# A change to a kernel

A Trainium2 kernel in raw Bass. Each change is traced through the code before it is run; then its result is given, and at the end why.

## The inputs

From the reference program:

~~~python
kernel_name = 'mk_decoder_preln_d1_seqx_r8_4acd30'
~~~

The reference program's inputs, by name, type and shape:

~~~text
x: float32 [32, 56, 256]
ctx_2048: float32 [32, 1500, 256]
mask_BxS2_ik0: int32 [32, 1500]
L0_attn_gamma: float32 [256]
L0_attn_Wq: float32 [256, 2048]
L0_attn_Wkv: float32 [256, 256]
L0_attn_Wo: float32 [2048, 256]
L0_xattn_Wq: float32 [256, 256]
L0_xattn_bq: float32 [256]
L0_xattn_Wk: float32 [256, 256]
L0_xattn_bk: float32 [256]
L0_xattn_Wv: float32 [256, 256]
L0_xattn_bv: float32 [256]
L0_xattn_Wo: float32 [256, 256]
L0_xattn_bo: float32 [256]
L0_xattn_ln_gamma: float32 [256]
L0_xattn_ln_beta: float32 [256]
L0_xattn_residual_scale: float32 []
L0_ffn_gate_w: float32 [1024, 256]
L0_ffn_gate_b: float32 [1024]
L0_ffn_val_w: float32 [1024, 256]
L0_ffn_val_b: float32 [1024]
L0_ffn_out_w: float32 [256, 1024]
L0_ffn_out_b: float32 [256]
~~~

## The kernel

This version passes the check below. Parts that the changes do not touch are left out, as marked.

~~~python
from contextlib import ExitStack
import numpy as np
import concourse.bass as bass
from concourse import mybir
from concourse.alu_op_type import AluOpType as ALU
F32 = mybir.dt.float32
F32R = mybir.dt.float32r
BF16 = mybir.dt.bfloat16
I32 = mybir.dt.int32
ACT = mybir.ActivationFunctionType
X = mybir.AxisListType.X
P = 128
BATCH, S, D = 32, 56, 256
T_CTX = 1500
DC = D // P
ROWS = 2 * S
PAIRS = BATCH // 2
AH, DH = 16, 128
XH, HD = 16, 16
HG, HJ = 4, 4
# ... lines 21 to 30 stand in the diff
BC = T_CTX // CHUNK
BT = T_CTX // TILE
PC = 2 * BC
PT = 2 * BT
QW = DC * HE * S
NT = PT // 2
BN = BT // 2
GATES = (7, 8)
SWAP = [HD + n % HD for n in range(2 * HD)]
VW = 2 * HD
ROUND = 12582912.0
LIMIT_LO, LIMIT_HI = float(np.exp(-50.0)), float(np.exp(50.0))
def wait_apart(eng, sem, value, open_sem):
    if not isinstance(value, int):
        value = eng.to_reg(value)
    eng.wait_ge(open_sem, 1)
    eng.wait_ge(sem, value)
class Chain:
    def __init__(self, eng, sem, base=0):
        self.eng, self.sem, self.base, self.n = eng, sem, base, 0
    def inc(self, ins):
        self.n += 1
        ins.then_inc(self.sem, 1)
    def value(self):
        return self.base + self.n
    def wait(self):
        self.eng.wait_ge(self.sem, self.value())
    def __call__(self, ins):
        self.inc(ins)
        self.wait()
def block_a(nc, dram, keep):
    rows, queries, gate_q, val_q, out_q, w_scale = keep
    ctx = ExitStack()
    with ctx:
        def sb(name, shape, dt=F32):
            return ctx.enter_context(nc.sbuf_tensor(name, shape, dt))
        def sem(name):
            return ctx.enter_context(nc.semaphore(name))
        w_q = sb("w_q", [P, DC, AH * DH])
        w_kv = sb("w_kv", [P, DC, 2 * DH])
        w_o = sb("w_o", [P, AH, D])
        w_xq = sb("w_xq", [P, DC, D])
        b_xq = sb("b_xq", [P, DC])
# ... lines 74 to 129 stand in the diff
        masked_ready = sem("masked_ready")
        exp_ready = sem("exp_ready")
        probs_ready_a = sem("probs_ready_a")
        probs_turned = sem("probs_turned")
# ... lines 134 to 159 stand in the diff
                c = src.shape[0] // P
                sp.dma_start(w_raw[:, :].rearrange("p (c n) -> p c n", c=c), src.rearrange(how, p=P))\
                  .then_inc(raw_in[n], 16)
# ... lines 163 to 387 stand in the diff
    with ctx:
        def sb(name, shape, dt=F32):
            return ctx.enter_context(nc.sbuf_tensor(name, shape, dt))
        def sem(name):
            return ctx.enter_context(nc.semaphore(name))
        raw = [sb(f"raw{n}", [P, DC, CHUNK]) for n in range(3)]
        high = [sb(f"high{n}", [P, DC, CHUNK], F32R) for n in range(2)]
        low = [sb(f"low{n}", [P, DC, CHUNK], F32R) for n in range(2)]
        w_f = sb("w_f", [P, 2, DC, D])
# ... lines 397 to 405 left out
        exps = [sb(f"exps{n}", [TILE, 2, HR, QW]) for n in range(2)]
        sums = sb("sums_b", [P, 2, HG, S])
# ... lines 408 to 418 left out
        stats = sb("stats_b", [ROWS, 6])
        moments = sb("moments_b", [ROWS, 2])
        var_eps = sb("var_eps_b", [ROWS, 1])
        rstd = sb("rstd_b", [ROWS, 1])
        minus_half = sb("minus_half_b", [ROWS, 1])
# ... lines 424 to 426 left out
        xq = sb("xq", [ROWS, D], BF16)
# ... lines 428 to 438 left out
        score_ps = ctx.enter_context(nc.psum_tensor("score_ps", [P, HR, 512], F32))
        proj_ps = [ctx.enter_context(nc.psum_tensor(f"proj_ps{n}", [P, 512], F32)) for n in range(2)]
# ... lines 441 to 465 left out
        var_ready = sem("var_ready_b")
        rstd_ready = sem("rstd_ready_b")
        xq_ready = sem("xq_ready_b")
# ... lines 469 to 495 left out
        def _(sp):
# ... lines 497 to 499 left out
            sp.dma_start(w_f[:, 0, :, :], SMALL_B[0][1]).then_inc(small_b, 16)
            sp.dma_start(w_f[:, 1, :, :], SMALL_B[1][1]).then_inc(small_b, 16)
            sp.dma_start(mask_i[:, :, :], dram["mask"]).then_inc(mask_in, 16)
            for c in range(3):
                load(c, 0, c)
            for to, of in SMALL_B[2:]:
                sp.dma_start(to, of).then_inc(small_b, 16)
            sp.wait_ge(setup_p, 3)
            for to, of in HEADS_B:
                sp.dma_start(to, of).then_inc(small_b, 16)
            def store(p):
                sp.wait_ge(out_ready, p + 1)
                sp.dma_start(out[p * ROWS:(p + 1) * ROWS, :], y_out[:, :]).then_inc(out_stored, 16)
            def body(i, first, last):
                for c in range(PC):
                    if last and c >= 3:
                        break
                    sp.wait_ge(low_ready, DC * (PC * i + c + 1))
# ... lines 518 to 525 left out
            sp.wait_ge(out_stored, 16 * PAIRS)
        @block.gpsimd
        def _(pool):
            nc.gpsimd.memset(minus_half[:, :], -0.5).then_inc(setup_p, 1)
# ... lines 530 to 535 left out
            def split_low(x, ring, load_n, r):
                for k in range(DC):
                    pool.wait_ge(high_ready, DC * x + k + 1)
                    pool.wait_ge(ctx_in[ring], 16 * load_n)
                    nc.gpsimd.tensor_tensor(low[r][:, k, :], raw[ring][:, k, :], high[r][:, k, :].bitcast(F32),
                                            ALU.subtract).then_inc(low_ready, 1)
            def spread_queries(n, r):
                for k in range(DC):
                    nc.gpsimd.tensor_tensor(
                        spread[r][:, k, :, :],
                        queries[:, k, n * S:(n + 1) * S].unsqueeze(1).to_broadcast([P, HE, S]),
                        head_of[:, :].unsqueeze(2).to_broadcast([P, HE, S]), ALU.mult).then_inc(spread_ready, 1)
# ... lines 548 to 683 left out
                def quantise(k, src, dst):
                    chain(nc.vector.tensor_reduce(amax[:, k:k + 1], src, X, ALU.max, apply_absolute_value=True))
                    chain(nc.vector.tensor_scalar(amax[:, k:k + 1], amax[:, k:k + 1], 1e-5, None, ALU.max))
                    chain(nc.vector.reciprocal(quant[:, k:k + 1], amax[:, k:k + 1]))
                    chain(nc.vector.tensor_scalar(quant[:, k:k + 1], quant[:, k:k + 1], 127.0, None, ALU.mult))
                    chain(nc.vector.tensor_scalar(src, src, quant[:, k:k + 1], ROUND, ALU.mult, ALU.add))
                    for n in ((0, 1) if k == 0 else (2,)):
                        chain.inc(nc.vector.tensor_scalar(dequant[:, n:n + 1], amax[:, k:k + 1], 1.0 / 127.0,
                                                          w_scale[0:ROWS, n:n + 1], ALU.mult, ALU.mult))
                    nc.vector.tensor_scalar(dst, src, -ROUND, None, ALU.add).then_inc(xq_ready if k == 0 else hq_ready, 1)
# ... lines 694 to 773 left out
        def _(pe):
# ... lines 775 to 834 left out
            def side(p, n, ready, value):
                if n:
                    pe.wait_ge(side_read, SIDES * p + n)
                pe.wait_ge(ready, value)
# ... lines 839 to 845 left out
                def turn_rows():
                    side(p, 1, xq_ready, p + 1)
                    for c in range(DC):
                        ins = nc.tensor.transpose(side_ps[:, c * ROWS // 2:(c + 1) * ROWS // 2].bitcast(BF16),
                                                  xq[:, c * P:(c + 1) * P], ident_h[0:ROWS, 0:ROWS])
                    ins.then_inc(side_ready, 1)
# ... lines 852 to 899 left out
def build(nc, dram, out):
    ctx = ExitStack()
    with ctx:
        def sb(name, shape, dt=F32):
            return ctx.enter_context(nc.sbuf_tensor(name, shape, dt))
        keep = (sb("rows", [ROWS, PAIRS, D]), sb("queries", [P, DC, BATCH * S]), sb("gate_q", [P, DC, HID], BF16),
                sb("val_q", [P, DC, HID], BF16), sb("out_q", [P, HID // P, D], BF16), sb("w_scale", [P, 3]))
        block_a(nc, dram, keep)
        block_b(nc, dram, out, keep)
def constants():
    inv_freq = (1.0 / np.float32(10000.0) ** (np.arange(0, DH, 2, dtype=np.float32) / np.float32(DH))).astype(np.float32)
# ... lines 911 to 917 stand in the diff
        "c_cos": np.concatenate([cos, cos], 0),
        "c_sin": np.concatenate([-sin, sin], 0),
        "c_causal": np.where(np.arange(S)[None, :] > pos[:, None], np.float32(-3e38), np.float32(0)).astype(np.float32),
        "c_head_of": (row[:, None] // HD % HE == np.arange(HE)[None, :]).astype(np.float32),
    }
def kernel(x, ctx_2048, mask_BxS2_ik0, L0_attn_gamma, L0_attn_Wq, L0_attn_Wkv, L0_attn_Wo, L0_xattn_Wq, L0_xattn_bq,
           L0_xattn_Wk, L0_xattn_bk, L0_xattn_Wv, L0_xattn_bv, L0_xattn_Wo, L0_xattn_bo, L0_xattn_ln_gamma,
           L0_xattn_ln_beta, L0_xattn_residual_scale, L0_ffn_gate_w, L0_ffn_gate_b, L0_ffn_val_w, L0_ffn_val_b,
           L0_ffn_out_w, L0_ffn_out_b):
# ... lines 927 to 945 left out
    dram = {name: nc.dram_tensor(f"in_{name}", v.shape, mybir.dt.from_np(v.dtype), kind="ExternalInput").ap()
# ... lines 947 to 951 left out
~~~

## The check

Each version is built for the chip and then run in the instruction-level simulator with its race detector on. The run must end, and the outputs must be finite and agree with the reference within bounds. A version can fail by a data race, a semaphore race, a deadlock, NaN or inf, wrong values, a read of memory that it has not written, or a refusal by the build. The simulator fills memory that was never written with NaN and refuses most reads of bytes that still belong to an earlier tile.

## Change 1, to the kernel above

~~~diff
--- before.py
+++ after.py
@@ -21,10 +21,14 @@
 HR, HE = 4, 2
 HID = 4 * D
 EPS = 1e-5
-GROUP = 8
+GROUP = 4
 GROUPS = BATCH // GROUP
 GP = GROUP // 2
 GR = GROUP * S
+AU = AH // 2
+SP = 64
+RING = 3
+TOTALS = (3, 7, 11)
 TILE = 125
 CHUNK = 500
 CT = CHUNK // TILE
@@ -74,56 +78,65 @@
         gamma = sb("gamma", [P, DC])
         cos = sb("cos", [P, S])
         sin = sb("sin", [P, S])
-        causal = sb("causal", [ROWS, S])
+        causal = sb("causal", [P, S])
         ident = sb("ident_a", [P, P])
         ones = sb("ones_a", [P, P])
         w_raw = sb("w_raw", [P, DC * HID])
         w_sum = sb("w_sum", [P, 3])
         w_inv = sb("w_inv", [P, 3])
-        stats = sb("stats", [ROWS, GP, 6])
-        moments = sb("moments", [ROWS, GP, 2])
-        var_eps = sb("var_eps", [ROWS, GP])
-        rstd = sb("rstd", [ROWS, GP])
-        minus_half = sb("minus_half", [ROWS, GP])
+        stats = sb("stats", [ROWS, PAIRS, 6])
+        moments = sb("moments", [ROWS, PAIRS, 2])
+        var_eps = sb("var_eps", [ROWS, PAIRS])
+        rstd = sb("rstd", [ROWS, PAIRS])
+        stats2 = sb("stats2", [ROWS, PAIRS, 6])
+        moments2 = sb("moments2", [ROWS, PAIRS, 2])
+        var_eps2 = sb("var_eps2", [ROWS, PAIRS])
+        rstd2 = sb("rstd2", [ROWS, PAIRS])
+        minus_half = sb("minus_half", [ROWS, PAIRS])
         normed = [sb(f"normed{n}", [ROWS, GP, D]) for n in range(2)]
-        xnT = sb("xnT", [P, DC, GR])
-        swapped = sb("swapped", [P, 2, GR])
-        by_cos = sb("by_cos", [P, 2, GR])
-        by_sin = sb("by_sin", [P, 2, GR])
-        keyT = sb("keyT", [P, GR])
-        qT = sb("qT", [P, AH // 2, GROUP, 2, S])
-        values = sb("values", [S, GROUP, DH])
-        masked = sb("masked", [ROWS, 2, AH // 2, S])
-        maxima = sb("maxima", [ROWS, 2, AH // 2])
-        probs = sb("probs", [ROWS, 2, AH // 2, S])
-        sums = sb("sums", [ROWS, 2, AH // 2])
-        probsT = sb("probsT", [S, AH // 2 * ROWS])
-        outT = sb("outT", [P, AH, GR])
-        banks = [ctx.enter_context(nc.psum_tensor(f"a_bank{i}", [P, 512], F32)) for i in range(8)]
-        proj_ps = banks[0:2]
-        score_ps = banks[2:4]
-        turn_ps = banks[4:6]
-        out_ps = banks[6:8]
-        x_in = sem("x_in")
+        normed2 = sb("normed2", [ROWS, D])
+        xnT = [sb(f"xnT{n}", [P, DC, GROUP, SP]) for n in range(2)]
+        xn2T = sb("xn2T", [P, DC, ROWS])
+        swapped = [sb(f"swapped{n}", [P, 2 * GR]) for n in range(4)]
+        by_cos = [sb(f"by_cos{n}", [P, 2 * GR]) for n in range(2)]
+        by_sin = [sb(f"by_sin{n}", [P, 2 * GR]) for n in range(2)]
+        keyT = [sb(f"keyT{n}", [P, GROUP, S]) for n in range(2)]
+        values = [sb(f"values{n}", [P, GP, DH]) for n in range(2)]
+        qT = [sb(f"qT{n}", [P, AU, GROUP, 2, SP]) for n in range(2)]
+        masked = sb("masked", [P, AU, 2, S])
+        maxima = sb("maxima", [P, AU, 2])
+        probs = sb("probs", [P, AU, 2, SP])
+        sums = sb("sums", [P, AU, 2])
+        probsT = [sb(f"probsT{n}", [P, AU // 2, 2, S]) for n in range(2)]
+        outT = [sb(f"outT{n}", [P, AH, ROWS]) for n in range(2)]
+        unit_ps = [ctx.enter_context(nc.psum_tensor(f"unit_ps{n}", [P, 512], F32)) for n in range(RING)]
+        score_ps = ctx.enter_context(nc.psum_tensor("a_score_ps", [P, 2, 512], F32))
+        turn_ps = ctx.enter_context(nc.psum_tensor("turn_ps", [P, AU // 2, P], F32))
+        out_ps = ctx.enter_context(nc.psum_tensor("out_ps", [P, 2, 512], F32))
+        x_in = [sem(f"x_in{n}") for n in range(2)]
         small_in = sem("small_in")
         small2_in = sem("small2_in")
-        wq_in = sem("wq_in")
+        wkv_in = sem("wkv_in")
+        wq_in = [sem(f"wq_in{n}") for n in range(4)]
         wo_in = sem("wo_in")
         raw_in = [sem(f"raw_in{n}") for n in range(3)]
+        pads_set = sem("pads_set")
+        ones_set = sem("ones_set")
+        step_a = sem("step_a")
+        w_sums = sem("w_sums")
         raw_used = sem("raw_used")
-        ones_set = sem("ones_set")
-        w_sums = sem("w_sums")
-        w_total = sem("w_total")
-        step_a = sem("step_a")
         var_ready = sem("var_ready")
         rstd_ready = sem("rstd_ready")
         normed_ready = sem("normed_ready")
-        turned = sem("turned")
+        var2_ready = sem("var2_ready")
+        rstd2_ready = sem("rstd2_ready")
+        normed2_ready = sem("normed2_ready")
+        unit_filled = sem("unit_filled")
+        unit_free = [sem(f"unit_free{n}") for n in range(RING)]
         xnT_ready = sem("xnT_ready")
-        proj_ready = sem("proj_ready")
+        xn2T_ready = sem("xn2T_ready")
         swap_ready = sem("swap_ready")
         rot_ready = sem("rot_ready")
-        v_ps_ready = sem("v_ps_ready")
         v_ready = sem("v_ready")
         scores_done = sem("scores_done")
         scores_read = sem("scores_read")
@@ -134,26 +147,53 @@
         probsT_ready = sem("probsT_ready")
         pv_done = sem("pv_done")
         outT_ready = sem("outT_ready")
-        y_done = sem("y_done")
-        y_read = sem("y_read")
-        xq_done = sem("xq_done")
         xq_ready = sem("xq_ready")
         SMALL = 5
         SMALL2 = 2
         W = [(dram["ffn_gate_wT"], "(c p) n -> p c n", gate_q), (dram["ffn_val_wT"], "(c p) n -> p c n", val_q),
              (dram["ffn_out_wT"], "(c p) n -> p c n", out_q)]
+        units = [("norm", 0), ("kv", 0)] + [("q", 0, u) for u in range(AU)] + [("norm", 1), ("kv", 1)]
+        for p in range(PAIRS):
+            g, j = divmod(p, GP)
+            more = [("q", g + 1, AU // 2 * j + k) for k in range(AU // 2)] if g + 1 < GROUPS else []
+            units += more[0:1]
+            if p >= 2:
+                units += [("xq", p - 2)]
+            if j and g + 2 < GROUPS:
+                units += [("norm", g + 2)]
+            units += more[1:2]
+            if p in TOTALS:
+                units += [("total", TOTALS.index(p))]
+            if p:
+                units += [("y", p - 1)]
+            units += more[2:4]
+            if p:
+                units += [("norm2", p - 1)]
+            if j and g + 2 < GROUPS:
+                units += [("kv", g + 2)]
+        units += [("xq", PAIRS - 2), ("y", PAIRS - 1), ("norm2", PAIRS - 1), ("xq", PAIRS - 1)]
+        UNIT = {name: n for n, name in enumerate(units)}
+        ROT = {name: n for n, name in enumerate([name for name in units if name[0] in ("kv", "q")])}
+        def bank(name):
+            return unit_ps[UNIT[name] % RING]
+        def free(name):
+            return unit_free[UNIT[name] % RING]
         block = ctx.enter_context(nc.Block())
         @block.sync
         def _(sp):
-            sp.dma_start(rows[:, :, :], dram["x"].rearrange("(n r) d -> r n d", r=ROWS)).then_inc(x_in, 16)
-            for to, of in ((ident, dram["c_ident"]), (cos, dram["c_cos"]), (sin, dram["c_sin"]),
-                           (causal, dram["c_causal"]), (gamma, dram["attn_gamma"])):
+            x = dram["x"].rearrange("(n r) d -> r n d", r=ROWS)
+            w = dram["attn_Wq"].rearrange("(c p) n -> p c n", p=P)
+            sp.dma_start(rows[:, 0:GP, :], x[:, 0:GP, :]).then_inc(x_in[0], 16)
+            for to, of in ((ident, dram["c_ident"]), (gamma, dram["attn_gamma"]), (cos, dram["c_cos"]), (sin, dram["c_sin"]),
+                           (causal, dram["c_causal"])):
                 sp.dma_start(to[:, :], of).then_inc(small_in, 16)
-            sp.dma_start(w_kv[:, :, :], dram["attn_Wkv"].rearrange("(c p) n -> p c n", p=P)).then_inc(wq_in, 16)
-            sp.dma_start(w_q[:, :, :], dram["attn_Wq"].rearrange("(c p) n -> p c n", p=P)).then_inc(wq_in, 16)
+            sp.dma_start(w_kv[:, :, :], dram["attn_Wkv"].rearrange("(c p) n -> p c n", p=P)).then_inc(wkv_in, 16)
+            for n in range(4):
+                sp.dma_start(w_q[:, :, 512 * n:512 * n + 512], w[:, :, 512 * n:512 * n + 512]).then_inc(wq_in[n], 16)
+            sp.dma_start(rows[:, GP:PAIRS, :], x[:, GP:PAIRS, :]).then_inc(x_in[1], 16)
+            sp.dma_start(w_o[:, :, :], dram["attn_Wo"].rearrange("(h p) n -> p h n", p=P)).then_inc(wo_in, 16)
             sp.dma_start(w_xq[:, :, :], dram["xattn_WqT"].rearrange("(c p) n -> p c n", p=P)).then_inc(small2_in, 16)
             sp.dma_start(b_xq[:, :], dram["xattn_bq"]).then_inc(small2_in, 16)
-            sp.dma_start(w_o[:, :, :], dram["attn_Wo"].rearrange("(h p) n -> p h n", p=P)).then_inc(wo_in, 16)
             for n, (src, how, _) in enumerate(W):
                 if n:
                     sp.wait_ge(raw_used, n)
@@ -163,225 +203,380 @@
         @block.gpsimd
         def _(pool):
             nc.gpsimd.memset(minus_half[:, :], -0.5).then_inc(ones_set, 1)
+            for n in range(2):
+                nc.gpsimd.memset(xnT[n][:, :, :, S:SP], 0.0).then_inc(pads_set, 1)
+            for n in range(2):
+                nc.gpsimd.memset(qT[n][:, :, :, :, S:SP], 0.0).then_inc(pads_set, 1)
+            nc.gpsimd.memset(probs[:, :, :, S:SP], 0.0).then_inc(pads_set, 1)
             nc.gpsimd.memset(ones[:, :], 1.0).then_inc(ones_set, 1)
             pool.wait_ge(ones_set, 2)
-            for n in range(2 * GROUPS):
+            for n, at in enumerate((slice(0, GP), slice(GP, PAIRS))):
                 pool.wait_ge(var_ready, n + 1)
-                nc.gpsimd.tensor_tensor(rstd[:, :], var_eps[:, :], minus_half[:, :], ALU.pow).then_inc(rstd_ready, 1)
+                nc.gpsimd.tensor_tensor(rstd[:, at], var_eps[:, at], minus_half[:, at], ALU.pow).then_inc(rstd_ready, 1)
+            for p in range(PAIRS):
+                pool.wait_ge(var2_ready, p + 1)
+                nc.gpsimd.tensor_tensor(rstd2[:, p:p + 1], var_eps2[:, p:p + 1], minus_half[:, p:p + 1], ALU.pow)\
+                  .then_inc(rstd2_ready, 1)
         @block.vector
         def _(dve):
             chain = Chain(dve, step_a)
-            for n, (src, _, dst) in enumerate(W):
-                dve.wait_ge(raw_in[n], 16)
-                nc.vector.tensor_reduce(w_sum[:, n:n + 1], w_raw[:, :], X, ALU.add, apply_absolute_value=True)\
-                  .then_inc(w_sums, 1)
-                dve.wait_ge(w_total, n + 1)
-                chain(nc.vector.tensor_scalar(w_scale[:, n:n + 1], turn_ps[0][:, n:n + 1], 1.0 / (D * HID), 1e-5,
-                                              ALU.mult, ALU.max))
-                chain(nc.vector.reciprocal(w_inv[:, n:n + 1], w_scale[:, n:n + 1]))
-                chain(nc.vector.tensor_scalar(w_raw[:, :], w_raw[:, :], w_inv[:, n:n + 1], ROUND, ALU.mult, ALU.add))
-                chain(nc.vector.tensor_scalar(w_raw[:, :], w_raw[:, :], -ROUND, -1.0, ALU.add, ALU.max))
-                nc.vector.tensor_scalar(dst[:, :, :].rearrange("p c n -> p (c n)"), w_raw[:, :], 1.0, None, ALU.min)\
-                  .then_inc(raw_used, 1)
-            dve.wait_ge(raw_used, 3)
-            base = chain.n
-            dve.wait_ge(x_in, 16)
-            dve.wait_ge(small_in, 16 * SMALL)
-            def norm(chain, g, extra, shift, which):
-                for p in range(GP):
-                    chain.inc(nc.vector.bn_stats(stats[:, p, :], rows[:, GP * g + p, :]))
-                wait_apart(dve, step_a, chain.value(), x_in)
-                for p in range(GP):
+            def norm_stats(first, last):
+                for p in range(first, last):
+                    chain.inc(nc.vector.bn_stats(stats[:, p, :], rows[:, p, :]))
+                chain.wait()
+                for p in range(first, last):
                     chain.inc(nc.vector.bn_aggr(moments[:, p, :], stats[:, p, :]))
                 chain.wait()
-                nc.vector.tensor_scalar(var_eps[:, :], moments[:, :, 1], extra, shift, ALU.mult, ALU.add)\
-                  .then_inc(var_ready, 1)
-                dve.wait_ge(rstd_ready, 2 * g + which + 1)
-                for p in range(GP):
-                    nc.vector.tensor_scalar(normed[which][:, p, :], rows[:, GP * g + p, :], moments[:, p, 0:1],
-                                            rstd[:, p:p + 1], ALU.subtract, ALU.mult).then_inc(normed_ready, 1)
-            cos8 = cos[:, :].unsqueeze(1).to_broadcast([P, GROUP, S])
-            sin8 = sin[:, :].unsqueeze(1).to_broadcast([P, GROUP, S])
-            def rotary(chain, g, r, dst):
-                dve.wait_ge(swap_ready, (AH + 1) * g + r + 1)
+                nc.vector.tensor_scalar(var_eps[:, first:last], moments[:, first:last, 1], 1.0 + EPS, EPS * EPS,
+                                        ALU.mult, ALU.add).then_inc(var_ready, 1)
+            def norm_rows(g):
+                dve.wait_ge(rstd_ready, 2 if g else 1)
+                for k in range(GP):
+                    p = GP * g + k
+                    nc.vector.tensor_scalar(normed[g % 2][:, k, :], rows[:, p, :], moments[:, p, 0:1], rstd[:, p:p + 1],
+                                            ALU.subtract, ALU.mult).then_inc(normed_ready, 1)
+            def rotary(name):
+                r, g = ROT[name], name[1]
+                w = GR if name[0] == "kv" else 2 * GR
+                n = w // S
+                def by_row(t):
+                    return t.rearrange("p (n s) -> p n s", s=S)
+                if name[0] == "kv":
+                    dve.wait_ge(v_ready, g + 1)
+                else:
+                    dve.wait_ge(swap_ready, r + 1)
+                chain.inc(nc.vector.tensor_tensor(by_row(by_cos[r % 2][:, 0:w]), by_row(bank(name)[:, 0:w]),
+                                                  cos[:, :].unsqueeze(1).to_broadcast([P, n, S]), ALU.mult))
+                chain.inc(nc.vector.tensor_tensor(by_row(by_sin[r % 2][:, 0:w]), by_row(swapped[r % 4][:, 0:w]),
+                                                  sin[:, :].unsqueeze(1).to_broadcast([P, n, S]), ALU.mult))
+                chain.wait()
+                nc.vector.sem_inc(free(name), 1)
+                if name[0] == "kv":
+                    dst = keyT[g % 2][:, :, :].rearrange("p b s -> p (b s)")
+                    nc.vector.tensor_tensor(dst, by_cos[r % 2][:, 0:w], by_sin[r % 2][:, 0:w], ALU.add).then_inc(rot_ready, 1)
+                else:
+                    dst = qT[g % 2][:, name[2], :, :, 0:S].rearrange("p b h s -> p h b s")
+                    nc.vector.tensor_tensor(dst, by_cos[r % 2][:, :].rearrange("p (h b s) -> p h b s", h=2, s=S),
+                                            by_sin[r % 2][:, :].rearrange("p (h b s) -> p h b s", h=2, s=S),
+                                            ALU.add).then_inc(rot_ready, 1)
+            def less_max(p):
+                dve.wait_ge(scores_done, p + 1)
                 chain.inc(nc.vector.tensor_tensor(
-                    by_cos[:, r % 2, :].rearrange("p (b s) -> p b s", b=GROUP),
-                    proj_ps[r % 2][:, 0:GR].rearrange("p (b s) -> p b s", b=GROUP), cos8, ALU.mult))
-                chain.inc(nc.vector.tensor_tensor(
-                    by_sin[:, r % 2, :].rearrange("p (b s) -> p b s", b=GROUP),
-                    swapped[:, r % 2, :].rearrange("p (b s) -> p b s", b=GROUP), sin8, ALU.mult))
+                    masked[:, :, :, :].rearrange("p u b s -> p b u s"),
+                    score_ps[:, :, 0:AU * S].rearrange("p b (u s) -> p b u s", s=S),
+                    causal[:, :].unsqueeze(1).unsqueeze(1).to_broadcast([P, 2, AU, S]), ALU.add))
                 chain.wait()
-                nc.vector.tensor_tensor(dst, by_cos[:, r % 2, :].rearrange("p (b s) -> p b s", b=GROUP),
-                                        by_sin[:, r % 2, :].rearrange("p (b s) -> p b s", b=GROUP), ALU.add).then_inc(rot_ready, 1)
-            def less_max(chain, g, b):
-                dve.wait_ge(scores_done, GROUP * g + b + 1)
-                chain.inc(nc.vector.tensor_tensor(
-                    masked[:, b % 2, :, :], score_ps[b % 2][0:ROWS, 0:GR].rearrange("p (u s) -> p u s", s=S),
-                    causal[:, :].unsqueeze(1).to_broadcast([ROWS, AH // 2, S]), ALU.add))
-                chain.wait()
-                chain(nc.vector.tensor_reduce(maxima[:, b % 2, :], masked[:, b % 2, :, :], X, ALU.max))
-                nc.vector.tensor_tensor(masked[:, b % 2, :, :], masked[:, b % 2, :, :],
-                                        maxima[:, b % 2, :].unsqueeze(2).to_broadcast([ROWS, AH // 2, S]),
+                nc.vector.sem_inc(scores_read, 1)
+                chain(nc.vector.tensor_reduce(maxima[:, :, :], masked[:, :, :, :], X, ALU.max))
+                nc.vector.tensor_tensor(masked[:, :, :, :], masked[:, :, :, :],
+                                        maxima[:, :, :].unsqueeze(3).to_broadcast([P, AU, 2, S]),
                                         ALU.subtract).then_inc(masked_ready, 1)
-            def normalise(chain, g, b):
-                dve.wait_ge(exp_ready, GROUP * g + b + 1)
-                chain(nc.vector.tensor_reduce(sums[:, b % 2, :], probs[:, b % 2, :, :], X, ALU.add))
-                chain(nc.vector.reciprocal(sums[:, b % 2, :], sums[:, b % 2, :]))
-                nc.vector.tensor_tensor(probs[:, b % 2, :, :], probs[:, b % 2, :, :],
-                                        sums[:, b % 2, :].unsqueeze(2).to_broadcast([ROWS, AH // 2, S]),
+            def normalise(p):
+                dve.wait_ge(exp_ready, p + 1)
+                chain(nc.vector.tensor_reduce(sums[:, :, :], probs[:, :, :, 0:S], X, ALU.add))
+                chain(nc.vector.reciprocal(sums[:, :, :], sums[:, :, :]))
+                nc.vector.tensor_tensor(probs[:, :, :, 0:S], probs[:, :, :, 0:S],
+                                        sums[:, :, :].unsqueeze(3).to_broadcast([P, AU, 2, S]),
                                         ALU.mult).then_inc(probs_ready_a, 1)
-            def residual(chain, g, p):
-                dve.wait_ge(y_done, GP * g + p + 1)
-                nc.vector.tensor_tensor(rows[:, GP * g + p, :], proj_ps[p % 2][0:ROWS, 0:D],
-                                        rows[:, GP * g + p, :], ALU.add).then_inc(y_read, 1)
-            STEPS = 2 * 2 * GP + 2 * (AH + 1) + 4 * GROUP
-            for g in range(GROUPS):
-                chain = Chain(dve, step_a, g * STEPS + base)
-                norm(chain, g, 1.0 + EPS, EPS * EPS, 0)
-                rotary(chain, g, 0, keyT[:, :].rearrange("p (b s) -> p b s", b=GROUP))
-                for h in range(AH):
-                    rotary(chain, g, h + 1, qT[:, h // 2, :, h % 2, :])
-                less_max(chain, g, 0)
-                for b in range(GROUP):
-                    if b + 1 < GROUP:
-                        less_max(chain, g, b + 1)
-                    normalise(chain, g, b)
-                    if b % 2 == 0 and b >= 4:
-                        residual(chain, g, b // 2 - 2)
-                residual(chain, g, GP - 2)
-                residual(chain, g, GP - 1)
-                wait_apart(dve, y_read, GP * g + GP, x_in)
-                norm(chain, g, 1.0, EPS, 1)
-                assert chain.n == STEPS
+            def residual(p):
+                dve.wait_ge(unit_filled, UNIT[("y", p)] + 1)
+                chain(nc.vector.tensor_tensor(rows[:, p, :], bank(("y", p))[0:ROWS, 0:D], rows[:, p, :], ALU.add))
+                nc.vector.sem_inc(free(("y", p)), 1)
+                chain(nc.vector.bn_stats(stats2[:, p, :], rows[:, p, :]))
+                chain(nc.vector.bn_aggr(moments2[:, p, :], stats2[:, p, :]))
+                nc.vector.tensor_scalar(var_eps2[:, p:p + 1], moments2[:, p, 1:2], EPS, None, ALU.add).then_inc(var2_ready, 1)
+            def norm2_rows(p):
+                dve.wait_ge(rstd2_ready, p + 1)
+                nc.vector.tensor_scalar(normed2[:, :], rows[:, p, :], moments2[:, p, 0:1], rstd2[:, p:p + 1],
+                                        ALU.subtract, ALU.mult).then_inc(normed2_ready, 1)
+            def quantise(n, part):
+                if part == 0:
+                    dve.wait_ge(raw_in[n], 16)
+                    nc.vector.tensor_reduce(w_sum[:, n:n + 1], w_raw[:, :], X, ALU.add, apply_absolute_value=True)\
+                      .then_inc(w_sums, 1)
+                elif part == 1:
+                    name = ("total", n)
+                    dve.wait_ge(unit_filled, UNIT[name] + 1)
+                    chain(nc.vector.tensor_scalar(w_scale[:, n:n + 1], bank(name)[:, 0:1], 1.0 / (D * HID), 1e-5,
+                                                  ALU.mult, ALU.max))
+                    nc.vector.sem_inc(free(name), 1)
+                    chain(nc.vector.reciprocal(w_inv[:, n:n + 1], w_scale[:, n:n + 1]))
+                    chain.inc(nc.vector.tensor_scalar(w_raw[:, :], w_raw[:, :], w_inv[:, n:n + 1], ROUND, ALU.mult, ALU.add))
+                elif part == 2:
+                    chain.wait()
+                    chain(nc.vector.tensor_scalar(w_raw[:, :], w_raw[:, :], -ROUND, -1.0, ALU.add, ALU.max))
+                    nc.vector.tensor_scalar(W[n][2][:, :, :].rearrange("p c n -> p (c n)"), w_raw[:, :], 1.0, None, ALU.min)\
+                      .then_inc(raw_used, 1)
+            dve.wait_ge(x_in[0], 16)
+            norm_stats(0, GP)
+            norm_rows(0)
+            dve.wait_ge(small_in, 16 * SMALL)
+            dve.wait_ge(pads_set, 5)
+            rotary(("kv", 0))
+            dve.wait_ge(x_in[1], 16)
+            norm_stats(GP, PAIRS)
+            norm_rows(1)
+            for u in range(AU):
+                rotary(("q", 0, u))
+            rotary(("kv", 1))
+            for p in range(PAIRS):
+                g, j = divmod(p, GP)
+                more = [("q", g + 1, AU // 2 * j + k) for k in range(AU // 2)] if g + 1 < GROUPS else []
+                less_max(p)
+                for name in more[0:1]:
+                    rotary(name)
+                normalise(p)
+                for name in more[1:2]:
+                    rotary(name)
+                if j == 0 and g + 2 < GROUPS:
+                    norm_rows(g + 2)
+                for n in range(3):
+                    if p - TOTALS[n] in (-1, 0, 1):
+                        quantise(n, p - TOTALS[n] + 1)
+                if p:
+                    residual(p - 1)
+                for name in more[2:3]:
+                    rotary(name)
+                if p:
+                    norm2_rows(p - 1)
+                for name in more[3:4]:
+                    rotary(name)
+                if j and g + 2 < GROUPS:
+                    rotary(("kv", g + 2))
+            residual(PAIRS - 1)
+            norm2_rows(PAIRS - 1)
         @block.scalar
         def _(act):
+            def normed_out(g):
+                name = ("norm", g)
+                act.wait_ge(unit_filled, UNIT[name] + 1)
+                for c in range(DC):
+                    nc.scalar.activation(xnT[g % 2][:, c, :, 0:S],
+                                         bank(name)[:, c * GR:(c + 1) * GR].rearrange("p (b s) -> p b s", s=S),
+                                         ACT.Copy, scale=gamma[:, c:c + 1]).then_inc(xnT_ready, 1)
+                act.wait_ge(xnT_ready, DC * (g + 1))
+                nc.scalar.sem_inc(free(name), 1)
+            def swap(name):
+                r = ROT[name]
+                w = GR if name[0] == "kv" else 2 * GR
+                act.wait_ge(unit_filled, UNIT[name] + 1)
+                if r >= 4:
+                    act.wait_ge(rot_ready, r - 3)
+                nc.scalar.copy(swapped[r % 4][0:64, 0:w], bank(name)[64:128, 0:w])
+                ins = nc.scalar.copy(swapped[r % 4][64:128, 0:w], bank(name)[0:64, 0:w])
+                ins.then_inc(swap_ready, 1)
+                if name[0] == "kv":
+                    g = name[1]
+                    nc.scalar.copy(values[g % 2][:, :, :].rearrange("p k n -> p (k n)"), bank(name)[:, D:2 * D])\
+                      .then_inc(v_ready, 1)
+            def exps(p):
+                act.wait_ge(masked_ready, p + 1)
+                nc.scalar.activation(probs[:, :, :, 0:S], masked[:, :, :, :], ACT.Exp, scale=DH ** -0.5).then_inc(exp_ready, 1)
+            def probs_out(p, k):
+                act.wait_ge(probs_turned, 2 * p + k + 1)
+                nc.scalar.copy(probsT[k][:, :, :, :],
+                               turn_ps[:, :, :].rearrange("p u (h s) -> p u h s", h=2)[:, :, :, 0:S]).then_inc(probsT_ready, 1)
+            def out_half(p, k, b):
+                act.wait_ge(pv_done, 2 * p + k + 1)
+                ins = nc.scalar.copy(outT[p % 2][:, AU * k:AU * (k + 1), b * S:(b + 1) * S],
+                                     out_ps[:, b, 0:AU * S].rearrange("p (h s) -> p h s", s=S))
+                ins.then_inc(outT_ready, 1)
+            def normed2_out(p):
+                name = ("norm2", p)
+                act.wait_ge(unit_filled, UNIT[name] + 1)
+                nc.scalar.copy(xn2T[:, :, :].rearrange("p c s -> p (c s)"), bank(name)[:, 0:DC * ROWS]).then_inc(xn2T_ready, 1)
+                act.wait_ge(xn2T_ready, p + 1)
+                nc.scalar.sem_inc(free(name), 1)
+            def queries_out(p):
+                name = ("xq", p)
+                act.wait_ge(unit_filled, UNIT[name] + 1)
+                for n in range(DC):
+                    nc.scalar.activation(queries[:, n, p * ROWS:(p + 1) * ROWS], bank(name)[:, n * ROWS:(n + 1) * ROWS],
+                                         ACT.Identity, bias=b_xq[:, n:n + 1]).then_inc(xq_ready, 1)
+                act.wait_ge(xq_ready, DC * (p + 1))
+                nc.scalar.sem_inc(free(name), 1)
             act.wait_ge(small_in, 16 * SMALL)
+            act.wait_ge(pads_set, 5)
+            normed_out(0)
+            swap(("kv", 0))
+            for u in range(AU):
+                swap(("q", 0, u))
+            normed_out(1)
+            swap(("kv", 1))
             act.wait_ge(small2_in, 16 * SMALL2)
-            for g in range(GROUPS):
-                for c in range(DC):
-                    act.wait_ge(turned, 2 * DC * g + c + 1)
-                    nc.scalar.activation(xnT[:, c, :], turn_ps[c][:, 0:GR], ACT.Copy, scale=gamma[:, c:c + 1])\
-                      .then_inc(xnT_ready, 1)
-                for r in range(AH + 1):
-                    act.wait_ge(proj_ready, (AH + 1) * g + r + 1)
-                    nc.scalar.copy(swapped[0:64, r % 2, :], proj_ps[r % 2][64:128, 0:GR])
-                    nc.scalar.copy(swapped[64:128, r % 2, :], proj_ps[r % 2][0:64, 0:GR]).then_inc(swap_ready, 1)
-                    if r == 0:
-                        for k in range(2):
-                            act.wait_ge(v_ps_ready, 2 * g + k + 1)
-                            nc.scalar.copy(values[:, 4 * k:4 * k + 4, :].rearrange("p b n -> p (b n)"),
-                                           score_ps[k][0:S, :]).then_inc(v_ready, 1)
-                def exps(b):
-                    act.wait_ge(masked_ready, GROUP * g + b + 1)
-                    if b >= 2:
-                        act.wait_ge(probs_turned, GROUP * g + b - 1)
-                    nc.scalar.activation(probs[:, b % 2, :, :], masked[:, b % 2, :, :], ACT.Exp,
-                                         scale=DH ** -0.5).then_inc(exp_ready, 1)
-                exps(0)
-                for b in range(GROUP):
-                    if b + 1 < GROUP:
-                        exps(b + 1)
-                    act.wait_ge(probs_turned, GROUP * g + b + 1)
-                    for k in range(2):
-                        ins = nc.scalar.copy(probsT[:, k * GR:(k + 1) * GR], turn_ps[k][0:S, 0:GR])
-                    ins.then_inc(probsT_ready, 1)
-                    act.wait_ge(pv_done, GROUP * g + b + 1)
-                    for k in range(2):
-                        ins = nc.scalar.copy(outT[:, 8 * k:8 * k + 8, S * b:S * b + S],
-                                             out_ps[k][:, 0:GR].rearrange("p (h s) -> p h s", s=S))
-                    ins.then_inc(outT_ready, 1)
-                for c in range(DC):
-                    act.wait_ge(turned, 2 * DC * g + DC + c + 1)
-                    nc.scalar.copy(xnT[:, c, :], turn_ps[c][:, 0:GR]).then_inc(xnT_ready, 1)
-                for n in range(DC):
-                    act.wait_ge(xq_done, DC * g + n + 1)
-                    nc.scalar.activation(queries[:, n, g * GR:(g + 1) * GR], out_ps[n % 2][:, 0:GR], ACT.Identity,
-                                         bias=b_xq[:, n:n + 1]).then_inc(xq_ready, 1)
+            for p in range(PAIRS):
+                g, j = divmod(p, GP)
+                more = [("q", g + 1, AU // 2 * j + k) for k in range(AU // 2)] if g + 1 < GROUPS else []
+                for name in more[0:1]:
+                    swap(name)
+                if p >= 2:
+                    queries_out(p - 2)
+                exps(p)
+                if j and g + 2 < GROUPS:
+                    normed_out(g + 2)
+                for name in more[1:2]:
+                    swap(name)
+                probs_out(p, 0)
+                for name in more[2:3]:
+                    swap(name)
+                out_half(p, 0, 0)
+                probs_out(p, 1)
+                out_half(p, 0, 1)
+                for name in more[3:4]:
+                    swap(name)
+                out_half(p, 1, 0)
+                out_half(p, 1, 1)
+                if p:
+                    normed2_out(p - 1)
+                if j and g + 2 < GROUPS:
+                    swap(("kv", g + 2))
+            queries_out(PAIRS - 2)
+            normed2_out(PAIRS - 1)
+            queries_out(PAIRS - 1)
         @block.tensor
         def _(pe):
-            pe.wait_ge(ones_set, 2)
-            for n in range(3):
-                pe.wait_ge(w_sums, n + 1)
-                nc.tensor.matmul(turn_ps[0][:, n:n + 1], ones[:, :], w_sum[:, n:n + 1], start=True, stop=True)\
-                  .then_inc(w_total, 1)
-            pe.wait_ge(small_in, 16 * SMALL)
-            pe.wait_ge(wq_in, 32)
-            pe.wait_ge(wo_in, 16)
-            pe.wait_ge(small2_in, 16 * SMALL2)
-            for g in range(GROUPS):
-                def turn_rows(which):
+            def begin(name):
+                n = UNIT[name]
+                if n >= RING:
+                    pe.wait_ge(unit_free[n % RING], n // RING)
+                return unit_ps[n % RING]
+            def norm_turn(g):
+                to = begin(("norm", g))
+                pe.wait_ge(normed_ready, GP * (g + 1))
+                for c in range(DC):
+                    for k in range(GP):
+                        at = c * GR + k * ROWS
+                        ins = nc.tensor.transpose(to[:, at:at + ROWS], normed[g % 2][:, k, c * P:(c + 1) * P],
+                                                  ident[0:ROWS, 0:ROWS])
+                ins.then_inc(unit_filled, 1)
+            def keys_values(g):
+                to = begin(("kv", g))
+                pe.wait_ge(xnT_ready, DC * (g + 1))
+                for c in range(DC):
+                    nc.tensor.matmul(to[:, 0:GR].rearrange("p (b s) -> p b s", s=S), w_kv[:, c, 0:DH],
+                                     xnT[g % 2][:, c, :, 0:S], start=(c == 0), stop=(c == DC - 1))
+                for k in range(GP):
                     for c in range(DC):
-                        for p in range(GP):
-                            if c == 0:
-                                pe.wait_ge(normed_ready, GP * (2 * g + which) + p + 1)
-                            ins = nc.tensor.transpose(turn_ps[c][:, p * ROWS:(p + 1) * ROWS],
-                                                      normed[which][:, p, c * P:(c + 1) * P], ident[0:ROWS, 0:ROWS])
-                        ins.then_inc(turned, 1)
-                turn_rows(0)
-                pe.wait_ge(xnT_ready, 2 * DC * g + DC)
-                for r in range(AH + 1):
-                    if r >= 2:
-                        pe.wait_ge(rot_ready, (AH + 1) * g + r - 1)
-                    w = w_kv[:, :, 0:DH] if r == 0 else w_q[:, :, (r - 1) * DH:r * DH]
+                        for b in range(2):
+                            ins = nc.tensor.matmul(to[SP * b:SP * b + SP, D + k * DH:D + (k + 1) * DH],
+                                                   xnT[g % 2][:, c, 2 * k + b, :], w_kv[:, c, DH:2 * DH],
+                                                   start=(c == 0), stop=(c == DC - 1), skip_group_check=True)
+                ins.then_inc(unit_filled, 1)
+            def heads_q(g, u):
+                to = begin(("q", g, u))
+                pe.wait_ge(xnT_ready, DC * (g + 1))
+                for h in range(2):
                     for c in range(DC):
-                        ins = nc.tensor.matmul(proj_ps[r % 2][:, 0:GR], w[:, c, :], xnT[:, c, :],
+                        at = (2 * u + h) * DH
+                        ins = nc.tensor.matmul(to[:, h * GR:(h + 1) * GR].rearrange("p (b s) -> p b s", s=S),
+                                               w_q[:, c, at:at + DH], xnT[g % 2][:, c, :, 0:S],
                                                start=(c == 0), stop=(c == DC - 1))
-                    ins.then_inc(proj_ready, 1)
-                    if r == 0:
-                        for b in range(GROUP):
-                            for c in range(DC):
-                                ins = nc.tensor.matmul(score_ps[b // 4][0:S, (b % 4) * DH:(b % 4 + 1) * DH],
-                                                       xnT[:, c, b * S:(b + 1) * S], w_kv[:, c, DH:2 * DH],
-                                                       start=(c == 0), stop=(c == DC - 1))
-                            if b % 4 == 3:
-                                ins.then_inc(v_ps_ready, 1)
-                pe.wait_ge(rot_ready, (AH + 1) * (g + 1))
-                pe.wait_ge(v_ready, 2 * g + 2)
-                def scores(b):
-                    if b >= 2:
-                        pe.wait_ge(masked_ready, GROUP * g + b - 1)
-                    for u in range(AH // 2):
-                        ins = nc.tensor.matmul(score_ps[b % 2][0:ROWS, u * S:(u + 1) * S],
-                                               qT[:, u, b, :, :].rearrange("p h s -> p (h s)"),
-                                               keyT[:, b * S:(b + 1) * S], start=True, stop=True)
-                    ins.then_inc(scores_done, 1)
-                def out_rows(p):
-                    pe.wait_ge(outT_ready, GROUP * g + 2 * p + 2)
-                    if p >= 2:
-                        pe.wait_ge(y_read, GP * g + p - 1)
-                    for h in range(AH):
-                        ins = nc.tensor.matmul(proj_ps[p % 2][0:ROWS, 0:D], outT[:, h, p * ROWS:(p + 1) * ROWS],
-                                               w_o[:, h, :], start=(h == 0), stop=(h == AH - 1))
-                    ins.then_inc(y_done, 1)
-                scores(0)
-                scores(1)
-                for b in range(GROUP):
-                    if b:
-                        pe.wait_ge(probsT_ready, GROUP * g + b)
-                    wait_apart(pe, probs_ready_a, GROUP * g + b + 1, wo_in)
-                    for u in range(AH // 2):
-                        ins = nc.tensor.transpose(turn_ps[u // 4][0:S, (u % 4) * ROWS:(u % 4 + 1) * ROWS],
-                                                  probs[:, b % 2, u, :], ident[0:ROWS, 0:ROWS])
-                    ins.then_inc(probs_turned, 1)
-                    if b + 2 < GROUP:
-                        scores(b + 2)
-                    if b >= 2 and b % 2 == 0:
-                        out_rows(b // 2 - 1)
-                    pe.wait_ge(probsT_ready, GROUP * g + b + 1)
-                    if b:
-                        pe.wait_ge(outT_ready, GROUP * g + b)
-                    for k in range(2):
-                        ins = nc.tensor.matmul(out_ps[k][:, 0:GR], values[:, b, :], probsT[:, k * GR:(k + 1) * GR],
-                                               start=True, stop=True)
-                    ins.then_inc(pv_done, 1)
-                out_rows(GP - 1)
-                turn_rows(1)
-                pe.wait_ge(xnT_ready, 2 * DC * (g + 1))
+                ins.then_inc(unit_filled, 1)
+            def scores(p):
+                g, j = divmod(p, GP)
+                pe.wait_ge(rot_ready, ROT[("kv", g)] + 1)
+                if p:
+                    pe.wait_ge(scores_read, p)
+                for u in range(AU):
+                    pe.wait_ge(rot_ready, ROT[("q", g, u)] + 1)
+                    for b in range(2):
+                        for h in range(2):
+                            ins = nc.tensor.matmul(score_ps[SP * h:SP * h + SP, b, u * S:(u + 1) * S],
+                                                   qT[g % 2][:, u, 2 * j + b, h, :], keyT[g % 2][:, 2 * j + b, :],
+                                                   start=True, stop=True, skip_group_check=True)
+                ins.then_inc(scores_done, 1)
+            def turn(p, k):
+                if k == 0:
+                    pe.wait_ge(probs_ready_a, p + 1)
+                if 2 * p + k:
+                    pe.wait_ge(probsT_ready, 2 * p + k)
+                for u in range(AU // 2):
+                    ins = nc.tensor.transpose(turn_ps[:, u, :],
+                                              probs[:, AU // 2 * k + u, :, :].rearrange("p b s -> p (b s)"), ident[:, :])
+                ins.then_inc(probs_turned, 1)
+            def out_heads(p, k):
+                g, j = divmod(p, GP)
+                pe.wait_ge(probsT_ready, 2 * p + k + 1)
+                pe.wait_ge(v_ready, g + 1)
+                if 2 * p + k:
+                    pe.wait_ge(outT_ready, 2 * (2 * p + k))
+                for b in range(2):
+                    ins = nc.tensor.matmul(out_ps[:, b, 0:AU * S], values[g % 2][SP * b:SP * b + SP, j, :],
+                                           probsT[k][SP * b:SP * b + SP, :, :, :].rearrange("p u h s -> p (u h s)"),
+                                           start=True, stop=True)
+                ins.then_inc(pv_done, 1)
+            def out_rows(p):
+                to = begin(("y", p))
+                pe.wait_ge(wo_in, 16)
+                pe.wait_ge(outT_ready, 4 * (p + 1))
+                for h in range(AH):
+                    ins = nc.tensor.matmul(to[0:ROWS, 0:D], outT[p % 2][:, h, :], w_o[:, h, :], start=(h == 0),
+                                           stop=(h == AH - 1))
+                ins.then_inc(unit_filled, 1)
+            def norm2_turn(p):
+                to = begin(("norm2", p))
+                pe.wait_ge(normed2_ready, p + 1)
+                for c in range(DC):
+                    ins = nc.tensor.transpose(to[:, c * ROWS:(c + 1) * ROWS], normed2[:, c * P:(c + 1) * P],
+                                              ident[0:ROWS, 0:ROWS])
+                ins.then_inc(unit_filled, 1)
+            def cross_q(p):
+                to = begin(("xq", p))
+                pe.wait_ge(small2_in, 16 * SMALL2)
+                pe.wait_ge(xn2T_ready, p + 1)
                 for n in range(DC):
                     for c in range(DC):
-                        ins = nc.tensor.matmul(out_ps[n % 2][:, 0:GR], w_xq[:, c, n * P:(n + 1) * P], xnT[:, c, :],
+                        ins = nc.tensor.matmul(to[:, n * ROWS:(n + 1) * ROWS], w_xq[:, c, n * P:(n + 1) * P], xn2T[:, c, :],
                                                start=(c == 0), stop=(c == DC - 1))
-                    ins.then_inc(xq_done, 1)
+                ins.then_inc(unit_filled, 1)
+            def total(n):
+                to = begin(("total", n))
+                pe.wait_ge(ones_set, 2)
+                pe.wait_ge(w_sums, n + 1)
+                nc.tensor.matmul(to[:, 0:1], ones[:, :], w_sum[:, n:n + 1], start=True, stop=True).then_inc(unit_filled, 1)
+            pe.wait_ge(small_in, 16 * SMALL)
+            norm_turn(0)
+            pe.wait_ge(wkv_in, 16)
+            pe.wait_ge(pads_set, 5)
+            keys_values(0)
+            for u in range(AU):
+                if u % 2 == 0:
+                    pe.wait_ge(wq_in[u // 2], 16)
+                heads_q(0, u)
+            norm_turn(1)
+            keys_values(1)
+            for p in range(PAIRS):
+                g, j = divmod(p, GP)
+                more = [AU // 2 * j + k for k in range(AU // 2)] if g + 1 < GROUPS else []
+                scores(p)
+                for u in more[0:1]:
+                    heads_q(g + 1, u)
+                if p >= 2:
+                    cross_q(p - 2)
+                if j and g + 2 < GROUPS:
+                    norm_turn(g + 2)
+                for u in more[1:2]:
+                    heads_q(g + 1, u)
+                if p in TOTALS:
+                    total(TOTALS.index(p))
+                if p:
+                    out_rows(p - 1)
+                turn(p, 0)
+                for u in more[2:3]:
+                    heads_q(g + 1, u)
+                out_heads(p, 0)
+                turn(p, 1)
+                for u in more[3:4]:
+                    heads_q(g + 1, u)
+                out_heads(p, 1)
+                if p:
+                    norm2_turn(p - 1)
+                if j and g + 2 < GROUPS:
+                    keys_values(g + 2)
+            cross_q(PAIRS - 2)
+            out_rows(PAIRS - 1)
+            norm2_turn(PAIRS - 1)
+            cross_q(PAIRS - 1)
 def block_b(nc, dram, out, keep):
     rows, queries, gate_q, val_q, out_q, w_scale = keep
     ctx = ExitStack()
@@ -911,7 +1106,7 @@
     angle = np.arange(S, dtype=np.float32)[:, None] * inv_freq[None, :]
     cos, sin = np.cos(angle).astype(np.float32).T, np.sin(angle).astype(np.float32).T
     row = np.arange(P)
-    pos = np.arange(ROWS) % S
+    pos = np.arange(P) % SP
     return {
         "c_ident": np.eye(P, dtype=np.float32),
         "c_ident_h": np.eye(P, dtype=mybir.dt.np(BF16)),
~~~

### Trace

1. The hunks, in diff order.
 - Constants: GROUP 8→4 (GROUPS=8, GP=2, GR=224); AU=8, SP=64, RING=3 and TOTALS added.
 - Buffers: two-deep xnT, keyT, values, qT, probsT and outT; four-deep swapped; single masked, probs, normed2 and xn2T. PSUM becomes three unit banks, score_ps (2), turn_ps (1) and out_ps (2).
 - Semaphores: x_in and wq_in are split; unit_filled, unit_free[3], pads_set, scores_read and the second-norm set are new.
 - `units`, `UNIT` and `ROT` tables, plus a new DMA order.
 - GpSimd: five pad memsets and two pow loops.
 - VectorE, ScalarE and TensorE: software-pipelined by pair.
 - Constant: `pos = np.arange(P) % SP`, so c_causal is [128,56].

2. Space. PSUM is 3+2+1+2 = 8 banks. Widest rows: norm 448 columns, q 448, kv 224 keys plus 256..511 values, turn 4·128=512, scores and out 448 each. All fit one bank. SBUF per partition: the kept tensors take about 43,020 bytes. Weights, w_raw and constants take about 46,800. The working buffers (qT 32,768, outT 14,336, swapped 7,168 and the rest) take about 88,100. The total is near 178,000 bytes, well below 208 KiB.

3. Unit order. `unit_filled` is one counter, so TensorE must fill in list order. The prelude is norm0, kv0, q0×8, norm1, kv1 in both. At p=3 (g=1, j=1) the list gives q0, xq1, norm3, q1, total0, y2, q2, q3, norm2(2), kv3. TensorE issues heads_q, cross_q(1), norm_turn(3), heads_q, total, out_rows(2), heads_q, heads_q, norm2_turn(2), keys_values(3), which matches. The tail xq14, y15, norm2 15, xq15 matches too. ROT order kv0, q0.., kv1, then four q per pair and kv, is the order of both `swap` and `rotary`.

4. Does each unit get freed exactly once, with unambiguous waits? norm, norm2 and xq are freed by ScalarE; kv, q, y and total by VectorE. `pe.wait_ge(unit_free[n % RING], n // RING)` precedes every refill, so the free of n+3 follows TensorE's observation of the free of n. Two engines share the semaphore, but their increments are causally chained. Each `sem_inc` is a sequencer operation, but it follows a `chain.wait()` or a wait such as `act.wait_ge(xnT_ready, DC * (g + 1))`, so completion is already established.

5. Ring deadlock, at p=3. xq1 needs kv... counting back three: the prior pair (j=0) ends q2, q3, norm2(1), so q0 needs old q2, xq1 needs old q3 and norm3 needs norm2(1). All come from earlier iterations. q1 needs q0: VectorE rotates it after less_max(3), which needs only scores(3). total needs xq1, freed at the start of ScalarE's iteration. y2 needs norm3, freed after exps(3). q2 needs q1, rotated after normalise(3). q3 needs total, freed in quantise part 1. norm2(2) needs y2, freed in residual(2). kv3 needs q2. None waits on its own successor.

6. The same question on ScalarE, in program order: probs_out(p,0), swap q2, out_half(p,0,0), probs_out(p,1), out_half(p,0,1), swap q3. TensorE issues turn 0, q2, out_heads 0, turn 1, q3, out_heads 1. turn 1 waits probsT_ready 2p+1, given before swap q2. out_heads 1 waits outT_ready 4p+2, given by out_half(p,0,1) before swap q3. The order closes. At p=0 q0 needs q(0,7), q1 norm1, q2 kv1 and q3 the new q0. At p=14 and 15 no q remains: xq12 needs q2 of 13, and xq13 needs xq12, freed in ScalarE's iteration 14. xq15 needs xq14, freed by queries_out(14).

7. Could a two-deep buffer be overwritten early? xnT[g%2] is rewritten in normed_out(g+2) after norm(g+2) is filled; heads_q(g) and keys_values(g) precede that on TensorE, and the Trainium skill's TensorE page states matmuls complete in program order. keyT[g%2] is rewritten after v_ready g+3, which follows kv(g+2), issued after scores(2g+1). values follow kv(g+2) and hence out_heads(2g+1,1). qT[(g+1)%2] follows a q unit issued after scores(2g-1). outT[p%2] is written after pv_done of pair p; out_rows(p-2) ran in iteration p-1.

8. Single buffers. masked is rewritten at less_max(p+1), after normalise(p) waited exp_ready p+1. probs is rewritten by exps(p+1), after probs_out(p,1) waited probs_turned 2p+2. normed2 is rewritten by norm2_rows(p-1) after normalise(p), whose scores(p) follows norm2_turn(p-2). xn2T is rewritten after norm2(p-1) is filled, behind cross_q(p-2). w_raw is reloaded only after raw_used, at p=4 and 8, ahead of the reductions at 6 and 10.

9. Swapped and the missing swap wait. `act.wait_ge(rot_ready, r - 3)` protects slot r%4. Keys wait v_ready rather than swap_ready; the values copy follows both swaps on ScalarE's strict FIFO and its increment is attached to that copy. It also keeps VectorE off the unit bank until ScalarE has finished reading, so no collision arises there.

10. Are padded elements ever NaN? xnT ×2, qT ×2 and probs make five memsets, and `pads_set, 5` is awaited by ScalarE, VectorE and TensorE. Value rows 56..63 and 120..127 are products of zero. Scores for pad query rows are zero, c_causal there is zero as pos is 56..63, and their softmax is finite. turn_ps rows for pad keys are zero, because probs columns 56..63 stay zero: exps and normalise write only 0:S.

11. Accumulation bits. In keys_values the order is k, c, b: b=0 and b=1 are both open at once in one bank, on partitions 0..63 and 64..127. The PSUM page makes clearing per bank and quadrant, so the second start leaves the first alone. k=1 starts after k=0 ended, and keys ended before values. scores are single matmuls into separate halves. out_heads uses row tiles 0 and 64 but different banks b, avoiding the row-tile collision.

12. Layout of numbers. turn output rows are (b, key) and columns (h, query); probsT is [u,h,s] per b, so out_ps column order is head 8k+2u+h, matching outT slice AU·k and w_o order. Rotary dst `p b h s -> p h b s` agrees with bank columns (h b s). Norm columns c·224+k·112 are (b s). wq_in[u//2] covers columns 256u..256u+255. Queries land at p·112. The second norm adds EPS, and the first keeps 1+EPS and EPS².

13. Operand legality. tensor_tensor operands have at most three free dimensions; the qT memset has four, within the tensor layout. VectorE has one PSUM input each time, and GpSimd touches SBUF only. `sem_inc` on an engine has no printed earlier use, so its acceptance rests on the builder.

14. Rows and statistics. All first-norm statistics are taken before any residual, and norm_rows(g+2) at p=2g reads pairs not yet updated. rstd waits 1 or 2, matching the pool's two slices; rstd2 counts p+1.

15. No fault emerged. The riskiest access is the refill of a three-deep unit bank while two engines read it, closed by `pe.wait_ge(unit_free[n % RING], n // RING)` with frees issued after completed reads. The forecast is a pass, with residual risk in unseen lines and builder checks.

Verdict before the run: it passes the check (chance of passing: 79 in 100).

### Result

The version passed the check. It also gave the right result on a Trainium2 chip.

## Why change 1 passed

A near version failed with a data race:

~~~text
PsumBankConflict: PSUM bank conflict (core 0): Activation READ(unit_ps1) and the earlier DVE READ(unit_ps1) both use PSUM bank 1, partitions 64-95, and nothing orders them: the earlier instruction is DVE instruction #8 and engine Activation is only synchronized with DVE instructions through #7.
Prior Instruction I-134 : DVE TensorTensor wait:S[unit_filled]>=2 out=[dt.float32@by_cos0_set:[[448, 128], [1, 224]]] in=[dt.float32@unit_ps1_set:[[512, 128], [1, 224]], dt.float32@cos_set:[[56, 128], [0, 4], [1, 56]]] op=AluOpType.mult  update:S[step_a]++1
[cut]
~~~

From that version to this one (the hunks that bear on the fault; 6 others are left out):

~~~diff
--- before.py
+++ after.py
@@ -242,8 +242,10 @@
                 def by_row(t):
                     return t.rearrange("p (n s) -> p n s", s=S)
-                dve.wait_ge(unit_filled, UNIT[name] + 1)
+                if name[0] == "kv":
+                    dve.wait_ge(v_ready, g + 1)
+                else:
+                    dve.wait_ge(swap_ready, r + 1)
                 chain.inc(nc.vector.tensor_tensor(by_row(by_cos[r % 2][:, 0:w]), by_row(bank(name)[:, 0:w]),
                                                   cos[:, :].unsqueeze(1).to_broadcast([P, n, S]), ALU.mult))
-                dve.wait_ge(swap_ready, r + 1)
                 chain.inc(nc.vector.tensor_tensor(by_row(by_sin[r % 2][:, 0:w]), by_row(swapped[r % 4][:, 0:w]),
                                                   sin[:, :].unsqueeze(1).to_broadcast([P, n, S]), ALU.mult))
@@ -368,8 +370,4 @@
                     nc.scalar.copy(values[g % 2][:, :, :].rearrange("p k n -> p (k n)"), bank(name)[:, D:2 * D])\
                       .then_inc(v_ready, 1)
-                    act.wait_ge(v_ready, g + 1)
-                else:
-                    act.wait_ge(swap_ready, r + 1)
-                nc.scalar.sem_inc(free(name), 1)
             def exps(p):
                 act.wait_ge(masked_ready, p + 1)
@@ -441,5 +439,5 @@
                 n = UNIT[name]
                 if n >= RING:
-                    pe.wait_ge(unit_free[n % RING], 2 * (n // RING))
+                    pe.wait_ge(unit_free[n % RING], n // RING)
                 return unit_ps[n % RING]
             def norm_turn(g):
~~~

The place most easily broken is the q or kv unit bank, which both ScalarE and VectorE read. In `swap`, ScalarE copies two halves of `bank(name)`, and for "kv" also columns `D:2 * D` into `values`. In `rotary`, VectorE multiplies the same bank by `cos`.

The passing version makes VectorE wait before its first bank read: `dve.wait_ge(v_ready, g + 1)` for kv, otherwise `dve.wait_ge(swap_ready, r + 1)`. Each increment is attached to ScalarE's last copy out of that bank, so the two engines' reads are ordered.

The near version waited only `unit_filled` there and asked for `swap_ready` after the `by_cos` multiply. Its message shows exactly that: the DVE TensorTensor with `wait:S[unit_filled]>=2`, writing `by_cos0` from `unit_ps1`, against an Activation read of `unit_ps1`, bank 1, partitions 64-95, with nothing ordering them. `UNIT[("kv", 0)]` is 1, so this is the first kv unit.

The rule is in the message and the PSUM page: two engines on one bank and quadrant conflict, reads against reads included. As ScalarE now finishes first, VectorE alone frees q and kv banks, so one increment per unit and `n // RING` suffice.

The trace in hindsight. The forecast was right. Step 9 decided it: it names the wait on `v_ready` and says it "keeps VectorE off the unit bank until ScalarE has finished reading". It treats kv explicitly; the q case rests on `swap_ready`, which it only mentions.

Step 1 is false in one name: it lists `scores_read` among the new semaphores, but `scores_read = sem("scores_read")` is an unchanged context line of the diff, and only its use is new.

Step 15 is loose in "while two engines read it": in q and kv units VectorE's reads follow ScalarE's, and every other unit has one reader. It ranks the refill as the riskiest access, but the near version failed at the two engines' reads of one bank.

Step 13's "tensor_tensor operands have at most three free dimensions" stands: the `masked`, `causal` and `qT` views each have three. Its doubt about `sem_inc` rested on the builder, and the result settles that the builder accepts it. Step 4's single free per unit agrees with the one-increment lines.

To carry over. When two engines read the same fill of one PSUM bank and quadrant, check that the second reader's wait proves the first reader's last read complete, as a semaphore attached to that read does, not merely that the bank is filled; then check that the number of frees per unit matches the refill wait.
